# A change to a kernel

A Trainium2 kernel in raw Bass. Each change is traced through the code before it is run; then its result is given, and at the end why.

## The inputs

From the reference program:

~~~python
kernel_name = 'mk_metaformer_d1_conv_nchw256_r4_5e6be4'
~~~

The reference program's inputs, by name, type and shape:

~~~text
x: float32 [8, 64, 16, 16]
L0_conv_w_qkv: float32 [192, 64]
L0_conv_w_dw: float32 [192, 1, 5, 5]
L0_conv_w_pw: float32 [24, 8, 8]
L0_conv_w_proj: float32 [64, 128]
L0_conv_bn_gamma: float32 [64]
L0_conv_bn_beta: float32 [64]
L0_conv_bn_mean: float32 [64]
L0_conv_bn_var: float32 [64]
L0_ffn_Wg: float32 [64, 8]
L0_ffn_bg: float32 [8]
L0_ffn_W1: float32 [8, 64, 256]
L0_ffn_b1: float32 [8, 256]
L0_ffn_W2: float32 [8, 256, 64]
L0_ffn_b2: float32 [8, 64]
~~~

## The kernel

This version passes the check below. Parts that the changes do not touch are left out, as marked.

~~~python
from contextlib import ExitStack
import concourse.bass as bass
from concourse import mybir
import numpy as np
F32 = mybir.dt.float32
F32R = mybir.dt.float32r
ALU = mybir.AluOpType
ACT = mybir.ActivationFunctionType
AX = mybir.AxisListType
B, C, H, W = 8, 64, 16, 16
N = H * W
G, I = 24, 8
QKV = G * I
DY = DX = 5
PAD = DY // 2
HEADS = 16
HD = HEADS * I
HH = HD // 2
KW = HH + 1
NW = HD + HEADS
E, HID, KC = 8, 256, 2
PAIRS = B // 2
PARTS = 2
OF_PART = PAIRS // PARTS
TILES = 4
PT = TILES * 128
LN_C_EPS, LN_T_EPS, BN_EPS, ATT_EPS = 1e-6, 1e-5, 1e-5, 1e-15
# ... lines 28 to 51 left out
def build(nc, x, w_qkv, w_dw, w_pw, w_proj, vectors, wg, w1, b1, w2, b2, consts, select, out):
    ctx = ExitStack()
    with ctx:
        def sb(name, shape, dt=F32):
            return ctx.enter_context(nc.sbuf_tensor(name, shape, dt))
        def sem(name):
            return ctx.enter_context(nc.semaphore(name))
        X = sb("X", [128, 4 * N])
        CEN = sb("CEN", [128, 128])
        IDT = sb("IDT", [128, 128])
# ... lines 62 to 64 left out
        PW = sb("PW", [128, G, I])
# ... lines 66 to 69 left out
        VEC = sb("VEC", [128, 4 * C + E])
        WG = sb("WG", [128, E])
        W1 = sb("W1", [128, E * HID])
# ... lines 73 to 81 stand in the diff
        WPM = sb("WPM", [128, 1])
        WGS = sb("WGS", [128, 2, E], F32R)
        WT = sb("WT", [2 * OF_PART * E, PARTS, N])
        W1H, W1L = sb("W1H", [128, E * HID], F32R), sb("W1L", [128, E * HID], F32R)
        PWQ = sb("PWQ", [128, 3, 2, I])
        RS = sb("RS", [128, SHIFTS, 2 * 3 * DY])
        BANDS = sb("BANDS", [128, 3 * 2 * DY, SHIFTS * I])
# ... lines 89 to 98 left out
        HEADWISE = sb("HEADWISE", [128, 3 * 2 * 640 + 2 * 4 * 512])
        QP = HEADWISE[:, 0:3840].rearrange("p (q g s j t) -> p q g s j t", q=3, g=2, s=PAIRS, j=5)
        CV = HEADWISE[:, 3840:].rearrange("p (n r t) -> p n r t", n=2, r=4)
        XB = sb("XB", [128, 2, 16, C])
        XBM = sb("XBM", [128, 16])
# ... lines 104 to 107 left out
        DEN = sb("DEN", [128, 2, TILES, HEADS])
# ... lines 109 to 138 left out
        outs = XP[:, :].rearrange("p (s n) -> p s n", s=PAIRS)
        PAR = CST[:, C_PAR:C_PAR + 2]
# ... lines 141 to 153 stand in the diff
        TOKEN_BANK = 5
        GATE_BANKS = 1, 4
        QUAD = 4
        WEIGHTED, ADDED_BY_POOL = 6, 4
        x_in, dw_in = [sem("x_in_0"), sem("x_in_1")], sem("dw_in")
        cst_in, sel_in, pw_in, wq_in = sem("cst_in"), sem("sel_in"), sem("pw_in"), sem("wq_in")
        ones_made, ident_made, centre_made = sem("ones_made"), sem("ident_made"), sem("centre_made")
        vec_in, w1_in, w2_in = sem("vec_in"), sem("w1_in"), sem("w2_in")
        b1_in, b2_in, wp_in = sem("b1_in"), sem("b2_in"), sem("wp_in")
        warm_set = sem("warm_set")
        pads_set = sem("pads_set")
        pwq_made, zeros_set = sem("pwq_made"), sem("zeros_set")
        rs_ready, rs_copied = sem("rs_ready"), sem("rs_copied")
        tokens_up, stats_done = sem("tokens_up"), sem("stats_done")
        wqc_ready, wqc_copied = sem("wqc_ready"), sem("wqc_copied")
        xp_v, xp_s, xp_p = sem("xp_v"), sem("xp_s"), sem("xp_p")
        var_ready, dev1_ready, r1_ready = sem("var_ready"), sem("dev1_ready"), sem("r1_ready")
        qkv_ready, scaled_v, scaled_s = sem("qkv_ready"), sem("scaled_v"), sem("scaled_s")
# ... lines 172 to 179 stand in the diff
        sq2_wanted, sq2_ready = sem("sq2_wanted"), sem("sq2_ready")
        v2_ready, r2_ready = sem("v2_ready"), sem("r2_ready")
        xh_ready, hi_ready = sem("xh_ready"), sem("hi_ready")
        a_filled, a_read = ([sem(f"a_{k}{s}") for s in range(PAIRS)] for k in ("filled", "read"))
        b_filled, b_read = ([sem(f"b_{k}{s}") for s in range(PAIRS)] for k in ("filled", "read"))
        A_KV, A_NUM, A_ATTT, A_XT = 1, 2, 3, 4
        B_QT, B_NUM, B_PROJ = 1, 2, 3
        gate_ready, gate_read = sem("gate_ready"), sem("gate_read")
        gap_ready, exp_ready, wdn_ready = sem("gap_ready"), sem("exp_ready"), sem("wdn_ready")
        turned, wt_read, tokens_read, wt_out = sem("turned"), sem("wt_read"), sem("tokens_read"), sem("wt_out")
        wb_in = [[sem(f"wb_in_{slot}{ep}") for ep in range(E // 2)] for slot in range(2)]
        h_ready, gelu_done, w2_done, y_read = sem("h_ready"), sem("gelu_done"), sem("w2_done"), sem("y_read")
        out_ready, stored, added = sem("out_ready"), sem("stored"), sem("added")
        wh_in, weighted, biased = sem("wh_in"), sem("weighted"), sem("biased")
        v_chain = sem("v_chain")
# ... lines 195 to 220 left out
        def masked_v(s, b):
            return (VM[:, s, 0, :, b, 0:HH].rearrange("p x (h i) -> p x h i", h=8), first_half(s, 2), PAR[:, b:b + 1])
# ... lines 223 to 289 left out
        def _(pool):
            pool.memset(WARM[:, :], 0.0).then_inc(warm_set, 1)
            pool.memset(IDT[:, :], 1.0).then_inc(ones_made, 1)
            pool.wait_ge(ones_made, 1)
            pool.affine_select(out=IDT[:, :], in_=IDT[:, :], pattern=[[1, 128]], compare_op=ALU.is_equal, fill=0.0,
# ... lines 295 to 299 left out
                pool.memset(CEN[same, same], -1.0 / C).then_inc(ones_made, 1)
            pool.wait_ge(ones_made, 4)
# ... lines 302 to 312 stand in the diff
            pool.memset(QP[:, :, :, :, 4, :].rearrange("p q g s t -> p (q g s) t"), 0.0).then_inc(zeros_set, 1)
            pool.wait_ge(cst_in, 16)
            pool.tensor_copy(VM[:, :, :, :, :, HH].rearrange("p s h r b -> p (s h r) b"),
                             PAR.unsqueeze(1).broadcast_to([128, 8 * PAIRS, 2])).then_inc(ones_set, 1)
# ... lines 317 to 323 left out
            pool.wait_ge(rs_copied, 1)
            pool.wait_ge(r1_ready, 1)
# ... lines 326 to 336 stand in the diff
                for x in (0, 2):
                    pool.tensor_copy(MS[:, 4 * s + x:4 * s + x + 2, 0:HH].rearrange("p x (h i) -> p x h i", h=8),
                                     first_half(s, 0)[:, 2 - x:4 - x]).then_inc(q_first, 1)
            def deviation(s):
                pool.wait_ge(v2_ready, s + 1)
                pool.tensor_tensor(SM[:, s, 1, :], SM[:, s, 0, :], HALF[:, 0:TILES], ALU.pow).then_inc(r2_ready, 1)
            def exponential(part):
                tiles = SOFTMAX_PARTS[part]
                pool.wait_ge(gap_ready, part + 1)
                pool.tensor_tensor(GAP[:, 1, tiles], EULER[:, tiles], GAP[:, 0, tiles], ALU.pow).then_inc(exp_ready, 1)
# ... lines 347 to 354 left out
            for e in range(ADDED_BY_POOL):
# ... lines 356 to 358 left out
                pool.tensor_tensor(outs[:, s, :], outs[:, s, :], WY[:, e % 4, :], ALU.add).then_inc(added, 1)
        @block.scalar
        def _(act):
            act.dma_start(WD[:, :], w_dw[0:DX * I, :]).then_inc(dw_in, 16)
# ... lines 363 to 365 left out
            act.activation(*in_token_order(0, 3, 4), ACT.Copy).then_inc(xp_s, 1)
            act.wait_ge(x_in[1], 16)
            act.activation(*in_token_order(1, 2, 4), ACT.Copy).then_inc(xp_s, 1)
            def scale_qkv(j, h):
                act.wait_ge(qkv_ready, j // 2 + 1)
                to, of = qkv_heads(j, h)
                act.activation(to, of, ACT.Copy, scale=R1[:, j, h:h + 1]).then_inc(scaled_s, 1)
            def copy_rs():
                act.wait_ge(rs_ready, 1)
                act.activation(RS[:, :, :].rearrange("p x d -> p (x d)"), PS[:, RS_BANK, 0:SHIFTS * 2 * 3 * DY], ACT.Copy)\
                    .then_inc(rs_copied, 1)
# ... lines 377 to 385 stand in the diff
            def place_own(n, g):
                act.wait_ge(heads_turned, 2 * n + g + 1)
                act.activation(blocks(n, g, 0), head_columns(n, g), ACT.Copy, scale=CST[:, C_OWN:C_OWN + 1]).then_inc(qp_s, 1)
            def take_conv(n):
                for r in (2, 3):
                    act.wait_ge(conv_ready, 4 * n + r + 1)
                    act.activation(CV[:, n, r, :], PS[:, CONV_BANKS[n][r], :], ACT.Copy).then_inc(cv_s, 1)
            def split_high():
                act.preload_act_table(ACT.Gelu)
                act.wait_ge(w1_in, 64)
                act.activation(W1H[:, :], W1[:, :], ACT.Copy).then_inc(w_high, 1)
                act.activation(WGS[:, 0, :], WG[:, :], ACT.Copy).then_inc(w_high, 1)
# ... lines 398 to 403 stand in the diff
                    act.activation(VM[:, s, 1, :, b, 0:HH], second_half(s, 0), ACT.Copy, scale=PAR[:, b:b + 1])
                act.activation(KR[:, s, :, HH:HD], second_half(s, 1), ACT.Relu).then_inc(second_by_s, 1)
            act.wait_ge(cst_in, 16)
            for n in range(3):
                place_own(n, 0)
# ... lines 409 to 430 stand in the diff
                    act.wait_ge(b_filled[s - 2], B_NUM)
                for b in range(2):
                    i = act.activation(
                        QT[:, s % 2, b, :].rearrange("p (y q r) -> p r q y", q=4, r=4),
                        PS[:, CHAIN_BANK[s] + 1, :].rearrange("p (r q b y) -> p b r q y", r=4, q=4, b=2)[:, b],
                        ACT.Relu)
                i.then_inc(b_read[s], 1)
            def copy_attt(s):
                act.wait_ge(a_filled[s], A_ATTT)
                if s >= 2:
                    act.wait_ge(b_filled[s - 2], B_PROJ)
                act.activation(ATTT[:, s % 2, :], PS[:, CHAIN_BANK[s], :], ACT.Copy).then_inc(a_read[s], 1)
            def square_xc(s):
                act.wait_ge(sq2_wanted, s + 1)
                if s >= 2:
                    act.wait_ge(v2_ready, s - 1)
                act.activation(SQ2[:, s % 2, :, 0:C], XC2[:, s % 2], ACT.Square, scale=C ** -0.5).then_inc(sq2_ready, 1)
            def copy_xs(s):
                act.wait_ge(a_filled[s], A_XT)
                act.activation(XS[:, s, :], PS[:, CHAIN_BANK[s], :], ACT.Copy).then_inc(a_read[s], 1)
            def read_tokens(s):
                act.wait_ge(turned, s + 1)
                if s % OF_PART == 0:
                    act.activation(WT[:, s // OF_PART, :], PS[0:2 * OF_PART * E, TOKEN_BANK, N:2 * N], ACT.Copy)\
                        .then_inc(wt_read, 1)
                act.activation(outs[:, s, :], PS[:, TOKEN_BANK, 0:N], ACT.Copy).then_inc(tokens_read, 1)
            def gelu(s, e):
                for k in range(KC * e, KC * e + KC):
                    n = KC * E * s + k
                    act.wait_ge(h_ready, n + 1)
                    if n >= HRING:
# ... lines 462 to 497 stand in the diff
                    gelu(s, e)
        @block.vector
        def _(dve):
            chain = [0]
            def link(i):
                chain[0] += 1
                i.then_inc(v_chain, 1)
                dve.wait_ge(v_chain, chain[0])
# ... lines 506 to 523 left out
            dve.scalar_tensor_tensor(out=VAR1[:, 3, :], in0=VAR1[:, 1, :], scalar=1.0 / C, in1=VAR1[:, 2, :],
                                     op0=ALU.mult, op1=ALU.add).then_inc(var_ready, 1)
# ... lines 526 to 532 left out
            dve.scalar_tensor_tensor(out=R1[:, :, :].rearrange("p j h -> p (j h)"), in0=NWT[:, 2, :], scalar=1.5,
                                     in1=NWT[:, 0, :], op0=ALU.add, op1=ALU.mult).then_inc(r1_ready, 1)
            dve.wait_ge(r1_ready, 1)
            def scale_qkv(j):
                dve.wait_ge(qkv_ready, j // 2 + 1)
                to, of = qkv_heads(j, 0)
                dve.tensor_scalar(to, of, R1[:, j, 0:1], None, ALU.mult).then_inc(scaled_v, 1)
            for j in range(8):
                scale_qkv(j)
            def place_before(n, g):
                dve.wait_ge(qp_s, 2 * n + g + 1)
                dve.wait_ge(zeros_set, 1)
                dve.scalar_tensor_tensor(out=blocks(n, g, 1), in0=head_columns(n, g), scalar=CST[:, C_BEFORE:C_BEFORE + 1],
                                         in1=blocks(n, g, 1), op0=ALU.mult, op1=ALU.add).then_inc(qp_v, 1)
            def take_conv(n):
                for r in (0, 1):
                    dve.wait_ge(conv_ready, 4 * n + r + 1)
                    dve.tensor_copy(CV[:, n, r, :], PS[:, CONV_BANKS[n][r], :]).then_inc(cv_v, 1)
# ... lines 551 to 559 stand in the diff
                    dve.tensor_scalar(VM[:, s, 1, :, b, 0:HH], second_half(s, 0), PAR[:, b:b + 1], None, ALU.mult)
                dve.tensor_scalar(KR[:, s, :, HH:HD], second_half(s, 1), 0.0, None, ALU.max).then_inc(second_by_v, 1)
            def second_q(s):
                dve.wait_ge(q_placed, s + 1)
# ... lines 564 to 608 stand in the diff
                    dve.wait_ge(b_filled[s - 2], B_NUM)
                kv = PS[:, CHAIN_BANK[s], 0:2 * KW].rearrange("p (b v) -> p b v", b=2)
                own = CST[:, C_HEAD:C_HEAD + HEADS].unsqueeze(1)
                for half in range(2):
                    rows, heads = slice(HH * half, HH * half + HH), slice(8 * half, 8 * half + 8)
                    dve.tensor_tensor(KV[rows, s % 2, :, rows].rearrange("p b (h v) -> p b h v", v=I),
                                      kv[rows, :, 0:HH].rearrange("p b (h v) -> p b h v", v=I),
# ... lines 616 to 635 stand in the diff
                return PS[:, CHAIN_BANK[s] + 1, :].rearrange("p (t k c) -> p k t c", t=TILES, k=2)
            def centre(s):
                dve.wait_ge(b_filled[s], B_PROJ)
                if s >= 2:
                    dve.wait_ge(xh_ready, s - 1)
# ... lines 641 to 646 stand in the diff
                                  ALU.add).then_inc(b_read[s], 1)
            def variance(s):
                dve.wait_ge(sq2_ready, s + 1)
                dve.tensor_reduce(SM[:, s, 0, :], SQ2[:, s % 2], AX.X, ALU.add).then_inc(v2_ready, 1)
            def scale(s):
                dve.wait_ge(r2_ready, s + 1)
                dve.wait_ge(sq2_wanted, s + 1)
                if s >= 2:
                    dve.wait_ge(a_filled[s - 2], A_XT)
                dve.tensor_tensor(XHL[:, s % 2, :, 0, :].bitcast(F32R), XC2[:, s % 2],
                                  SM[:, s, 1, :].unsqueeze(2).broadcast_to([128, TILES, C]), ALU.mult).then_inc(hi_ready, 1)
            def low(s):
                dve.wait_ge(hi_ready, s + 1)
                for t in range(TILES):
                    i = dve.scalar_tensor_tensor(out=XHL[:, s % 2, t, 1, :].bitcast(F32R), in0=XC2[:, s % 2, t],
                                                 scalar=SM[:, s, 1, t:t + 1], in1=XHL[:, s % 2, t, 0, :],
                                                 op0=ALU.mult, op1=ALU.subtract)
                i.then_inc(xh_ready, 1)
            def read_gates(part):
                tiles = SOFTMAX_PARTS[part]
                count = tiles.stop - tiles.start
                dve.wait_ge(gate_ready, part + 1)
                logits = LOGITS[:, tiles, :]
                of = PS[:, GATE_BANKS[part], 0:2 * E * count].rearrange("p (t k e) -> p k t e", k=2, e=E)
                link(dve.tensor_tensor(logits, of[:, 0], VEC[:, 4 * C:4 * C + E].unsqueeze(1)
                                       .broadcast_to([128, count, E]), ALU.add))
                dve.tensor_tensor(logits, of[:, 1], logits, ALU.add).then_inc(gate_read, 1)
                dve.wait_ge(gate_read, part + 1)
            def gaps(part):
                tiles = SOFTMAX_PARTS[part]
                for t in range(tiles.start, tiles.stop):
                    i = dve.max(LARGEST[:, t, :], LOGITS[:, t, :])
                link(i)
                dve.tensor_tensor(GAP[:, 0, tiles], LARGEST[:, tiles, 1], LARGEST[:, tiles, 0],
                                  ALU.subtract).then_inc(gap_ready, 1)
# ... lines 682 to 764 left out
            def finish():
                s = PAIRS - 1
                dve.wait_ge(added, ADDED_BY_POOL)
                for e in range(ADDED_BY_POOL, WEIGHTED):
                    dve.wait_ge(y_read, E * s + e + 1)
                    link(dve.tensor_tensor(outs[:, s, :], outs[:, s, :], WY[:, e % 4, :], ALU.add))
# ... lines 771 to 817 stand in the diff
            for n in range(2, (PAIRS - 1) * E // 2):
# ... lines 819 to 827 left out
        def _(pe):
# ... lines 829 to 831 left out
            def warm_up(count, bank):
                for _ in range(count):
                    mm(bank, (0, 128), WARM[:, :], WARM[:, :], True, True)
# ... lines 835 to 859 left out
            def rs():
                pe.wait_ge(sel_in, 16)
                pe.wait_ge(dw_in, 16)
                for n in range(SHIFTS):
                    for r in range(4):
                        at = 2 * 3 * DY * n
                        i = pe.matmul(PS[32 * r:32 * r + 32, RS_BANK, at:at + 2 * 3 * DY].rearrange("p (g d) -> p g d", g=2),
# ... lines 867 to 872 stand in the diff
                        rows = slice(C * h, C * h + C)
                        i = mm(QKV_BANKS[jp][h], (QKV * (j % 2), QKV * (j % 2) + QKV),
                               pixel(j, rows), WQC[rows, :], True, True)
# ... lines 876 to 892 stand in the diff
                    for s in pairs:
                        i = pe.transpose(PS[:, TURNED_BANKS[n][g], 128 * s:128 * s + 128],
# ... lines 895 to 926 stand in the diff
                rows = slice(32 * r, 32 * r + 32)
                at = BLOCK * I * (1 - after)
                return pe.matmul(
                    PS[32 * c:32 * c + 32, CONV_BANKS[n][r], :].rearrange("p (t y) -> p t y", y=H)[:, :, y0:y1],
                    BANDS[rows, DY * (2 * q + g) + dy, at:at + BLOCK * I],
                    QP[rows, q, g, :, after:after + 4, :].rearrange("p s j (b y) -> p s (j b) y", b=2)
                    [:, :, :, y0 + dy - PAD:y1 + dy - PAD], start=first, stop=last)
# ... lines 934 to 964 stand in the diff
            turn_heads(1, (0, 2), False)
# ... lines 966 to 969 left out
            turn_heads(2, range(PAIRS), True)
# ... lines 971 to 988 stand in the diff
                    for half in (0, 1) if r % 2 == 0 else (1, 0):
                        rows = slice(HH * half, HH * half + HH)
                        i = pe.matmul(PS[rows, CHAIN_BANK[s], 0:2 * KW], KR[:, s, r, rows],
                                      VM[:, s, half, r].rearrange("p b v -> p (b v)"), start=r == 0, stop=r == 3)
                i.then_inc(a_filled[s], 1)
            def qt(s):
                pe.wait_ge(q_first, 2 * PAIRS)
                pe.wait_ge(q_added, s + 1)
                for r in range(4):
                    i = pe.transpose(PS[:, CHAIN_BANK[s] + 1, 128 * r:128 * r + 128], MS[:, 4 * s + r, 0:HD], IDT[:, :])
                i.then_inc(b_filled[s], 1)
            def num(s):
                pe.wait_ge(a_read[s], A_KV)
                pe.wait_ge(b_read[s], B_QT)
                for t in range(TILES):
                    i = mm(CHAIN_BANK[s] + t // 2, (NW * (t % 2), NW * (t % 2) + NW),
                           QT[:, s % 2, t // 2, 128 * (t % 2):128 * (t % 2) + 128], KV[:, s % 2, t // 2, :], True, True)
                    if t == 1:
                        i.then_inc(a_filled[s], 1)
                i.then_inc(b_filled[s], 1)
            def attt(s):
                pe.wait_ge(a_read[s], A_NUM)
                pe.wait_ge(b_read[s], B_NUM)
                for t in range(TILES):
                    i = pe.transpose(PS[:, CHAIN_BANK[s], 128 * t:128 * t + 128], ATT[:, s % 2, t, :], IDT[:, :])
                i.then_inc(a_filled[s], 1)
            def proj(s):
                pe.wait_ge(a_read[s], A_ATTT)
                pe.wait_ge(wps_ready, 1)
                for t in range(TILES):
                    i = mm(CHAIN_BANK[s] + 1, (128 * t, 128 * t + 128), ATTT[:, s % 2, 128 * t:128 * t + 128],
                           WPS[:, :, :].rearrange("p k c -> p (k c)"), True, True)
                i.then_inc(b_filled[s], 1)
            def xt(s):
                pe.wait_ge(xh_ready, s + 1)
                for t in range(TILES):
                    i = pe.transpose(PS[:, CHAIN_BANK[s], 128 * t:128 * t + 128],
                                     XHL[:, s % 2, t].rearrange("p k c -> p (k c)"), IDT[:, :])
                i.then_inc(a_filled[s], 1)
            def gate(part):
# ... lines 1029 to 1040 left out
            def tokens(s):
# ... lines 1042 to 1054 left out
            def first_layer(s, e):
# ... lines 1056 to 1070 left out
            def second_layer(s, e):
# ... lines 1072 to 1084 left out
                else:
                    pe.wait_ge(a_read[2], A_XT)
                    pe.wait_ge(b_read[2], B_PROJ)
# ... lines 1088 to 1093 left out
                for k, b in ((0, 0), (0, 1), (1, 1), (1, 0)):
                    i = pe.matmul(PS[C * b:C * b + C, bank, at:end],
# ... lines 1096 to 1148 stand in the diff
                tokens(s)
                for e in range(QUAD):
                    first_layer(s, e)
                for e in range(QUAD, E):
                    second_layer(s - 1, e)
                for e in range(QUAD, E):
                    first_layer(s, e)
# ... lines 1156 to 1191 left out
~~~

## The check

Each version is built for the chip and then run in the instruction-level simulator with its race detector on. The run must end, and the outputs must be finite and agree with the reference within bounds. A version can fail by a data race, a semaphore race, a deadlock, NaN or inf, wrong values, a read of memory that it has not written, or a refusal by the build. The simulator fills memory that was never written with NaN and refuses most reads of bytes that still belong to an earlier tile.

## Change 1, to the kernel above

~~~diff
--- before.py
+++ after.py
@@ -73,9 +73,10 @@
         B1 = sb("B1", [128, E * KC])
         W2 = sb("W2", [128, E * KC, C])
         B2 = sb("B2", [128, E])
-        INV = sb("INV", [128, 2, C])
         BIAS = sb("BIAS", [128, C])
-        HALF = sb("HALF", [128, C])
+        INV = sb("INV", [128, 5, C])
+        EPS2 = sb("EPS2", [128, 1])
+        HALF = sb("HALF", [128, TILES])
         EULER = sb("EULER", [128, 16])
         EPS1 = sb("EPS1", [128, 1])
         WPS = sb("WPS", [128, 2, C])
@@ -141,13 +142,13 @@
         PS = ctx.enter_context(nc.psum_tensor("PS", [128, 8, 512], F32))
         SOFTMAX_PARTS = slice(0, OF_PART * TILES), slice(OF_PART * TILES, PAIRS * TILES)
         STATS_BANKS, WQC_BANK, WARM_BANK = (0, 1, 6, 2), 7, 7
-        WARM_UPS, WARM_UPS_BEFORE_QKV, WARM_UPS_BEFORE_CONV, TILE_BANKS = 3, 6, 4, (7, 5)
+        WARM_UPS, WARM_UPS_BEFORE_CONV, TILE_BANKS = 3, 1, (7, 5)
         RS_BANK = 3
-        XT_BANKS = (6, 2)
+        XT_BANKS = (4, 5)
         QKV_BANKS = (0, 1), (2, 6), (3, 4), (5, 7)
         TURNED_BANKS = (0, 1), (2, 6), (3, 4)
         CONV_BANKS = (5, 7, 0, 1), (6, 2, 3, 4)
-        BACK_BANKS, BACK_Q_BANKS = (0, 1, 5, 7), (3, 4, 5, 2)
+        BACK_BANKS, BACK_Q_BANKS = (7, 0, 5, 4), (3, 1, 2, 3)
         CHAIN_BANK = (6, 0, 2, 4)
         H_FEW, H_MANY, FEW = (6, 7), (0, 1, 6, 7), 6
         Y_BANKS, LAST_Y_BANKS = (2, 3, 4), (2, 3, 4, 5, 6, 7, 0, 1)
@@ -172,8 +173,8 @@
         heads_turned, qp_v, qp_s = sem("heads_turned"), sem("qp_v"), sem("qp_s")
         band_p, conv_ready, cv_v, cv_s = sem("band_p"), sem("conv_ready"), sem("cv_v"), sem("cv_s")
         back_turned, q_turned, q_first, q_placed, q_added = sem("back_turned"), sem("q_turned"), sem("q_first"), sem("q_placed"), sem("q_added")
-        xt_ready, xb_ready = sem("xt_ready"), sem("xb_ready")
-        bn_guarded, inv_ready, wps_ready = sem("bn_guarded"), sem("inv_ready"), sem("wps_ready")
+        xt_ready, xb_copied, xb_ready = sem("xt_ready"), sem("xb_copied"), sem("xb_ready")
+        inv_ready, wps_ready = sem("inv_ready"), sem("wps_ready")
         w_high, w_low = sem("w_high"), sem("w_low")
         ones_set, k_first, v_first = sem("ones_set"), sem("k_first"), sem("v_first")
         second_by_v, second_by_s = sem("second_by_v"), sem("second_by_s")
@@ -302,11 +303,12 @@
             pool.affine_select(out=CEN[:, :], in_=CEN[:, :], pattern=[[1, 128]], compare_op=ALU.not_equal,
                                fill=1.0 - 1.0 / C, base=0, channel_multiplier=-1).then_inc(centre_made, 1)
             pool.memset(EPS1[:, :], LN_C_EPS).then_inc(pads_set, 1)
+            pool.memset(EPS2[:, :], BN_EPS).then_inc(pads_set, 1)
             pool.memset(HALF[:, :], -0.5).then_inc(pads_set, 1)
             pool.memset(EULER[:, :], float(np.e)).then_inc(pads_set, 1)
             pool.memset(SQ2[:, :, :, C:C + 1], LN_T_EPS).then_inc(pads_set, 1)
             pool.memset(KV[:, :, :, :], 0.0).then_inc(pads_set, 1)
-            pool.wait_ge(pads_set, 5)
+            pool.wait_ge(pads_set, 6)
             for k in range(2):
                 pool.wait_ge(x_in[k], 16)
                 pool.tensor_copy(*in_token_order(k, 2 - k, 3 - k)).then_inc(xp_p, 1)
@@ -326,11 +328,6 @@
             for n in range(3):
                 for g in range(2):
                     pool.tensor_tensor(*band_factors(2 - n, g), ALU.mult).then_inc(band_p, 1)
-            pool.wait_ge(vec_in, 16)
-            pool.tensor_scalar(INV[:, 0, :], VEC[:, 3 * C:4 * C], BN_EPS, None, ALU.add).then_inc(bn_guarded, 1)
-            pool.wait_ge(bn_guarded, 1)
-            pool.tensor_tensor(INV[:, 1, 0:C // 2], INV[:, 0, 0:C // 2], HALF[:, 0:C // 2], ALU.pow).then_inc(inv_ready, 1)
-            pool.tensor_tensor(INV[:, 1, C // 2:C], INV[:, 0, C // 2:C], HALF[:, C // 2:C], ALU.pow).then_inc(inv_ready, 1)
             pool.wait_ge(scaled_v, 8)
             pool.wait_ge(scaled_s, 8)
             for s in range(PAIRS):
@@ -377,9 +374,15 @@
             act.wait_ge(wqc_ready, 1)
             act.activation(WQC[:, :], PS[:, WQC_BANK, 0:QKV], ACT.Copy).then_inc(wqc_copied, 1)
             copy_rs()
+            def take_input(k):
+                act.wait_ge(xt_ready, k + 1)
+                act.activation(XB[:, 0, :, :].rearrange("p (h t) c -> p t h c", h=2)[:, 4 * k:4 * k + 4],
+                               PS[:, XT_BANKS[k], :].rearrange("p (t h c) -> p t h c", t=4, h=2), ACT.Copy).then_inc(xb_copied, 1)
             act.wait_ge(var_ready, 1)
-            act.wait_ge(pads_set, 5)
+            act.wait_ge(pads_set, 6)
             act.activation(DEV1[:, :], VAR1[:, 3, :], ACT.Sqrt, bias=EPS1[:, :]).then_inc(dev1_ready, 1)
+            take_input(0)
+            take_input(1)
             act.wait_ge(r1_ready, 1)
             for j in range(8):
                 scale_qkv(j, 1)
@@ -398,6 +401,10 @@
             def first_k(s):
                 act.activation(KR[:, s, :, 0:HH].rearrange("p x (h i) -> p x h i", h=8), first_half(s, 1), ACT.Relu)\
                     .then_inc(k_first, 1)
+            def first_v(s):
+                for b in range(2):
+                    to, of, mask = masked_v(s, b)
+                    act.activation(to, of, ACT.Copy, scale=mask).then_inc(v_first, 1)
             def second_heads(s):
                 act.wait_ge(back_turned, s + 1)
                 for b in range(2):
@@ -409,22 +416,19 @@
                 place_own(n, 1)
             act.wait_ge(scaled_v, 8)
             act.wait_ge(scaled_s, 8)
+            act.wait_ge(vec_in, 16)
+            act.activation(INV[:, 1, :], VEC[:, 3 * C:4 * C], ACT.Sqrt, bias=EPS2[:, :]).then_inc(inv_ready, 1)
             for s in range(PAIRS):
                 first_k(s)
             split_high()
+            for s in range(PAIRS):
+                first_v(s)
             take_conv(0)
             take_conv(1)
-            second_heads(2)
-            second_heads(3)
             def place_q(s):
                 act.wait_ge(q_turned, s + 1)
                 to, of = second_of_q(s, 0)
                 act.activation(to, of, ACT.Copy).then_inc(q_placed, 1)
-            place_q(0)
-            place_q(1)
-            second_heads(1)
-            place_q(2)
-            place_q(3)
             def relu_qt(s):
                 act.wait_ge(b_filled[s], B_QT)
                 if s >= 2:
@@ -462,36 +466,46 @@
                         act.wait_ge(w2_done, (n - HRING) // KC + 1)
                     act.activation(hidden(n), PS[:, h_bank(n), :], ACT.Gelu, bias=B1[:, k:k + 1]).then_inc(gelu_done, 1)
             act.wait_ge(b1_in, 16)
+            second_heads(1)
+            place_q(0)
+            place_q(1)
             relu_qt(0)
             relu_qt(1)
+            place_q(2)
+            place_q(3)
             copy_attt(0)
             relu_qt(2)
-            relu_qt(3)
             square_xc(0)
             copy_attt(1)
+            second_heads(3)
+            copy_xs(0)
+            square_xc(1)
+            relu_qt(3)
+            gelu(0, 0)
             copy_attt(2)
-            square_xc(1)
-            copy_xs(0)
-            gelu(0, 0)
+            copy_xs(1)
+            gelu(0, 1)
             square_xc(2)
             copy_attt(3)
-            gelu(0, 1)
-            copy_xs(1)
             gelu(0, 2)
+            gelu(0, 3)
+            gelu(0, 4)
+            copy_xs(2)
+            gelu(0, 5)
             square_xc(3)
-            gelu(0, 3)
-            copy_xs(2)
-            gelu(0, 4)
-            gelu(0, 5)
             gelu(0, 6)
             read_tokens(0)
+            gelu(0, 7)
+            gelu(1, 0)
             copy_xs(3)
-            gelu(0, 7)
-            for e in range(QUAD):
-                gelu(1, e)
+            gelu(1, 1)
+            gelu(1, 2)
             read_tokens(1)
-            for e in range(QUAD, E):
-                gelu(1, e)
+            gelu(1, 3)
+            gelu(1, 4)
+            gelu(1, 5)
+            gelu(1, 6)
+            gelu(1, 7)
             for s in (2, 3):
                 read_tokens(s)
                 for e in range(E):
@@ -551,9 +565,6 @@
             def split_low(part):
                 cols = slice(E * HID // 2 * part, E * HID // 2 * (part + 1))
                 dve.tensor_tensor(W1L[:, cols], W1[:, cols], W1H[:, cols].bitcast(F32), ALU.subtract).then_inc(w_low, 1)
-            def first_v(s):
-                for b in range(2):
-                    dve.tensor_scalar(*masked_v(s, b), None, ALU.mult).then_inc(v_first, 1)
             def second_heads(s):
                 dve.wait_ge(back_turned, s + 1)
                 for b in range(2):
@@ -564,45 +575,46 @@
                 to, of = second_of_q(s, 1)
                 dve.tensor_tensor(to, of, to, ALU.add).then_inc(q_added, 1)
             def normalisation():
-                dve.wait_ge(inv_ready, 2)
-                dve.wait_ge(vec_in, 16)
+                dve.wait_ge(inv_ready, 1)
                 dve.wait_ge(wp_in, 16)
-                link(dve.tensor_tensor(INV[:, 0, :], INV[:, 1, :], VEC[:, 0:C], ALU.mult))
-                link(dve.tensor_tensor(BIAS[:, :], VEC[:, 2 * C:3 * C], INV[:, 0, :], ALU.mult))
-                link(dve.tensor_tensor(BIAS[:, :], VEC[:, C:2 * C], BIAS[:, :], ALU.subtract))
+                var = VEC[:, 3 * C:4 * C]
+                link(dve.reciprocal(INV[:, 2, :], INV[:, 1, :]))
+                link(dve.scalar_tensor_tensor(out=INV[:, 3, :], in0=var, scalar=BN_EPS, in1=INV[:, 2, :],
+                                              op0=ALU.add, op1=ALU.mult))
+                link(dve.scalar_tensor_tensor(out=INV[:, 4, :], in0=INV[:, 3, :], scalar=-0.5, in1=INV[:, 2, :],
+                                              op0=ALU.mult, op1=ALU.mult))
+                link(dve.scalar_tensor_tensor(out=INV[:, 3, :], in0=INV[:, 4, :], scalar=1.5, in1=INV[:, 2, :],
+                                              op0=ALU.add, op1=ALU.mult))
+                link(dve.tensor_tensor(INV[:, 0, :], INV[:, 3, :], VEC[:, 0:C], ALU.mult))
+                dve.tensor_tensor(BIAS[:, :], VEC[:, 2 * C:3 * C], INV[:, 0, :], ALU.mult)
                 link(dve.tensor_tensor(WPS[:, 0, :], WP[:, :], INV[:, 0, :], ALU.mult))
+                dve.tensor_tensor(BIAS[:, :], VEC[:, C:2 * C], BIAS[:, :], ALU.subtract)
                 link(dve.tensor_reduce(WPM[:, :], WPS[:, 0, :], AX.X, ALU.add))
                 dve.scalar_tensor_tensor(out=WPS[:, 1, :], in0=WPM[:, :].broadcast_to([128, C]), scalar=-1.0 / C,
                                          in1=WPS[:, 0, :], op0=ALU.mult, op1=ALU.add).then_inc(wps_ready, 1)
             def residual():
-                for k in range(2):
-                    dve.wait_ge(xt_ready, k + 1)
-                    i = dve.tensor_tensor(
-                        XB[:, 0, :, :].rearrange("p (h t) c -> p t h c", h=2)[:, 4 * k:4 * k + 4],
-                        PS[:, XT_BANKS[k], :].rearrange("p (t h c) -> p t h c", t=4, h=2),
-                        BIAS[:, :].unsqueeze(1).unsqueeze(1).broadcast_to([128, 4, 2, C]), ALU.add)
-                    i.then_inc(xb_ready, 1)
+                dve.wait_ge(xb_copied, 2)
+                dve.tensor_tensor(XB[:, 0, :, :], XB[:, 0, :, :], BIAS[:, :].unsqueeze(1).broadcast_to([128, 16, C]), ALU.add)\
+                    .then_inc(xb_ready, 1)
             def centred_residual():
-                dve.wait_ge(xb_ready, 2)
+                dve.wait_ge(xb_ready, 1)
                 link(dve.tensor_reduce(XBM[:, :], XB[:, 0, :, :], AX.X, ALU.add))
-                link(dve.scalar_tensor_tensor(out=XB[:, 1, :, :], in0=XBM[:, :].unsqueeze(2).broadcast_to([128, 16, C]),
-                                              scalar=-1.0 / C, in1=XB[:, 0, :, :], op0=ALU.mult, op1=ALU.add))
+                dve.scalar_tensor_tensor(out=XB[:, 1, :, :], in0=XBM[:, :].unsqueeze(2).broadcast_to([128, 16, C]),
+                                         scalar=-1.0 / C, in1=XB[:, 0, :, :], op0=ALU.mult, op1=ALU.add).then_inc(xb_ready, 1)
             dve.wait_ge(cst_in, 16)
             for n in range(3):
                 place_before(n, 0)
                 place_before(n, 1)
             dve.wait_ge(scaled_s, 8)
-            for s in range(PAIRS):
-                first_v(s)
+            normalisation()
+            residual()
             dve.wait_ge(w_high, 2)
             split_low(0)
             split_low(1)
             dve.tensor_tensor(WGS[:, 1, :], WG[:, :], WGS[:, 0, :].bitcast(F32), ALU.subtract).then_inc(w_low, 1)
             take_conv(0)
-            normalisation()
+            centred_residual()
             take_conv(1)
-            second_heads(0)
-            residual()
             def read_kv(s):
                 dve.wait_ge(a_filled[s], A_KV)
                 if s >= 2:
@@ -616,20 +628,22 @@
                                       own[rows, :, heads].unsqueeze(3).broadcast_to([HH, 2, 8, I]), ALU.mult)
                 dve.tensor_tensor(KV[:, s % 2, :, HD:NW], kv[:, :, HH:KW].broadcast_to([128, 2, HEADS]),
                                   own.broadcast_to([128, 2, HEADS]), ALU.mult).then_inc(a_read[s], 1)
-            def attend(s):
+            def quotients_of(s):
+                return PS[:, CHAIN_BANK[s]:CHAIN_BANK[s] + 2, 0:2 * NW].rearrange("p k (t v) -> p k t v", t=2)
+            def reciprocals(s):
                 dve.wait_ge(a_filled[s], A_NUM)
                 dve.wait_ge(b_filled[s], B_NUM)
-                nd = PS[:, CHAIN_BANK[s]:CHAIN_BANK[s] + 2, 0:2 * NW].rearrange("p k (t v) -> p k t v", t=2)
-                link(dve.tensor_scalar(DEN[:, 0, :, :].rearrange("p (k t) h -> p k t h", k=2), nd[:, :, :, HD:NW],
+                link(dve.tensor_scalar(DEN[:, 0, :, :].rearrange("p (k t) h -> p k t h", k=2), quotients_of(s)[:, :, :, HD:NW],
                                        ATT_EPS, None, ALU.add))
                 link(dve.reciprocal(DEN[:, 1, :, :].rearrange("p t h -> p (t h)"),
                                     DEN[:, 0, :, :].rearrange("p t h -> p (t h)")))
+            def divide(s):
                 if s >= 2:
                     dve.wait_ge(a_filled[s - 2], A_ATTT)
                 for k, read in enumerate((a_read[s], b_read[s])):
                     dve.tensor_tensor(
                         ATT[:, s % 2, 2 * k:2 * k + 2, :].rearrange("p t (h v) -> p t h v", v=I),
-                        nd[:, k, :, 0:HD].rearrange("p t (h v) -> p t h v", v=I),
+                        quotients_of(s)[:, k, :, 0:HD].rearrange("p t (h v) -> p t h v", v=I),
                         DEN[:, 1, 2 * k:2 * k + 2, :].unsqueeze(3).broadcast_to([128, 2, HEADS, I]), ALU.mult)\
                         .then_inc(read, 1)
             def projected(s):
@@ -641,6 +655,7 @@
                 dve.tensor_tensor(XC2[:, s % 2], projected(s)[:, 1], XB[:, 1, TILES * s:TILES * s + TILES, :], ALU.add)\
                     .then_inc(sq2_wanted, 1)
             def whole(s):
+                dve.wait_ge(b_filled[s], B_PROJ)
                 dve.tensor_tensor(X2[:, 2 * s:2 * s + 2].rearrange("p h b c -> p b h c"),
                                   projected(s)[:, 0].rearrange("p (b h) c -> p b h c", b=2),
                                   XB[:, 0, TILES * s:TILES * s + TILES, :].rearrange("p (b h) c -> p b h c", b=2),
@@ -771,47 +786,53 @@
                 dve.wait_ge(w2_done, E * PAIRS)
                 bank, at, end = y_part(s, WEIGHTED)
                 dve.tensor_tensor(outs[:, s, :], PS[:, bank, at:end], outs[:, s, :], ALU.add).then_inc(out_ready, 1)
+            second_heads(0)
             second_q(0)
+            second_heads(2)
             second_q(1)
             read_kv(0)
+            read_kv(1)
+            reciprocals(0)
+            divide(0)
             second_q(2)
             second_q(3)
-            centred_residual()
-            read_kv(1)
-            attend(0)
-            read_kv(2)
-            attend(1)
+            reciprocals(1)
+            divide(1)
+            dve.wait_ge(xb_ready, 2)
             centre(0)
             whole(0)
             variance(0)
-            attend(2)
-            read_kv(3)
+            read_kv(2)
             scale(0)
             low(0)
             centre(1)
+            reciprocals(2)
+            variance(1)
+            divide(2)
+            read_kv(3)
+            scale(1)
             whole(1)
-            attend(3)
-            variance(1)
+            low(1)
+            reciprocals(3)
+            divide(3)
+            whole(2)
             centre(2)
-            whole(2)
-            scale(1)
-            low(1)
+            read_gates(0)
             variance(2)
-            centre(3)
-            whole(3)
+            gaps(0)
             scale(2)
             low(2)
-            read_gates(0)
-            gaps(0)
-            variance(3)
+            whole(3)
+            centre(3)
             places(0)
             softmax(0)
+            variance(3)
             scale(3)
             low(3)
-            dve.wait_ge(b2_in, 32)
             read_gates(1)
             gaps(1)
             places(1)
+            dve.wait_ge(b2_in, 32)
             combine(0, 0)
             combine(0, 1)
             softmax(1)
@@ -867,6 +888,12 @@
                                       SEL[:, I * (SHIFTS - 1 - n):I * (SHIFTS - 1 - n) + BLOCK * I],
                                       WD[:, :].rearrange("k (g r d) -> k r g d", g=2, r=4)[:, r], start=True, stop=True)
                 i.then_inc(rs_ready, 1)
+            def turn_input():
+                for t in range(8):
+                    i = pe.transpose(PS[:, XT_BANKS[t // 4], 128 * (t % 4):128 * (t % 4) + 128],
+                                     X[:, 128 * t:128 * t + 128], IDT[:, :])
+                    if t % 4 == 3:
+                        i.then_inc(xt_ready, 1)
             def qkv(jp):
                 for j in (2 * jp, 2 * jp + 1):
                     for h in (0, 1) if j % 2 == 0 else (1, 0):
@@ -876,17 +903,18 @@
                 i.then_inc(qkv_ready, 1)
             pe.wait_ge(ident_made, 1)
             turn_tokens(0)
-            warm_up(1, WARM_BANK)
             turn_tokens(1)
             centre_weights()
             rs()
-            warm_up(WARM_UPS_BEFORE_QKV, TILE_BANKS[1])
+            turn_input()
             pe.wait_ge(wqc_copied, 1)
             pe.wait_ge(stats_done, 2)
             qkv(0)
             qkv(1)
             pe.wait_ge(rs_copied, 1)
+            pe.wait_ge(xb_copied, 1)
             qkv(2)
+            pe.wait_ge(xb_copied, 2)
             qkv(3)
             def turn_heads(n, pairs, last):
                 for g in range(2):
@@ -895,32 +923,26 @@
                                          MSQ[:, s, 2 - n, 4 * g:4 * g + 4].rearrange("p h x i -> p (h x i)"), IDT[:, :])
                     if last:
                         i.then_inc(heads_turned, 1)
-            def turn_back():
-                pe.wait_ge(cv_v, 2)
-                pe.wait_ge(cv_s, 2)
-                for s in range(PAIRS):
-                    for r in range(4):
-                        i = pe.transpose(PS[:, BACK_BANKS[s], :].rearrange("p (x k r o) -> p r k x o", x=4, k=4, r=4)[:, r],
-                                         CV[:, 0, r, 128 * s:128 * s + 128], IDT[:, :])
-                    i.then_inc(back_turned, 1)
-            def turn_back_q():
-                pe.wait_ge(cv_v, 4)
-                pe.wait_ge(cv_s, 4)
-                for s in range(PAIRS):
-                    if s == 2:
-                        pe.wait_ge(second_by_s, 1)
-                    if s == 3:
-                        pe.wait_ge(xb_ready, 2)
-                    for r in range(4):
-                        i = pe.transpose(PS[:, BACK_Q_BANKS[s], :].rearrange("p (x k r o) -> p r k x o", x=4, k=4, r=4)[:, r],
-                                         CV[:, 1, r, 128 * s:128 * s + 128], IDT[:, :])
-                    i.then_inc(q_turned, 1)
-            def turn_input():
-                for t in range(8):
-                    i = pe.transpose(PS[:, XT_BANKS[t // 4], 128 * (t % 4):128 * (t % 4) + 128],
-                                     X[:, 128 * t:128 * t + 128], IDT[:, :])
-                    if t % 4 == 3:
-                        i.then_inc(xt_ready, 1)
+            def turn_back(s):
+                if s == 0:
+                    pe.wait_ge(cv_v, 2)
+                    pe.wait_ge(cv_s, 2)
+                if BACK_BANKS[s] == CONV_BANKS[1][3]:
+                    pe.wait_ge(cv_s, 4)
+                for r in range(4):
+                    i = pe.transpose(PS[:, BACK_BANKS[s], :].rearrange("p (x k r o) -> p r k x o", x=4, k=4, r=4)[:, r],
+                                     CV[:, 0, r, 128 * s:128 * s + 128], IDT[:, :])
+                i.then_inc(back_turned, 1)
+            def turn_back_q(s):
+                if s == 0:
+                    pe.wait_ge(cv_v, 4)
+                    pe.wait_ge(cv_s, 4)
+                if s == 3:
+                    pe.wait_ge(q_added, 1)
+                for r in range(4):
+                    i = pe.transpose(PS[:, BACK_Q_BANKS[s], :].rearrange("p (x k r o) -> p r k x o", x=4, k=4, r=4)[:, r],
+                                     CV[:, 1, r, 128 * s:128 * s + 128], IDT[:, :])
+                i.then_inc(q_turned, 1)
             LINES = (PAD, 0, 1, 3, 4)
             def tap(n, r, c, q, g, after, dy, first, last):
                 y0, y1 = max(0, PAD - dy), min(H, H + PAD - dy)
@@ -934,31 +956,34 @@
             def conv_vk():
                 taps = [(after, dy) for dy in LINES for after in (0, 1)]
                 pe.wait_ge(band_p, 4)
+                pe.wait_ge(qp_v, 1)
+                for r in range(3):
+                    tap(0, r, 0, 2, 0, *taps[0], True, False)
                 pe.wait_ge(qp_v, 2)
-                for m in (0, 1):
+                tap(0, 3, 0, 2, 0, *taps[0], True, False)
+                for c, m in ((1, 0), (0, 1), (1, 1), (0, 2)):
                     for r in range(4):
-                        for c in (0, 1):
-                            tap(0, r, c, 2, c, *taps[m], m == 0, False)
+                        tap(0, r, c, 2, c, *taps[m], m == 0, False)
                 pe.wait_ge(qp_v, 4)
                 for m in (0, 1):
-                    for r in range(4):
-                        for c in (2, 3):
+                    for c in (2, 3):
+                        for r in range(4):
                             tap(0, r, c, 1, c - 2, *taps[m], m == 0, False)
                 for m in range(2, len(taps)):
-                    for r in range(4):
-                        for c in range(4):
+                    for c in range(1 if m == 2 else 0, 4):
+                        for r in range(4):
                             i = tap(0, r, c, 2 - c // 2, c % 2, *taps[m], False, m == len(taps) - 1)
-                        if m == len(taps) - 1:
-                            i.then_inc(conv_ready, 1)
+                            if c == 3 and m == len(taps) - 1:
+                                i.then_inc(conv_ready, 1)
             def conv_q():
                 pe.wait_ge(band_p, 6)
                 pe.wait_ge(qp_v, 6)
                 for m, dy in enumerate(LINES):
-                    for r in range(4):
-                        for c in range(4):
+                    for c in range(4):
+                        for r in range(4):
                             i = tap(1, r, c, 0, c % 2, c // 2, dy, m == 0, m == DY - 1)
-                        if m == DY - 1:
-                            i.then_inc(conv_ready, 1)
+                            if c == 3 and m == DY - 1:
+                                i.then_inc(conv_ready, 1)
             pe.wait_ge(scaled_v, 4)
             pe.wait_ge(scaled_s, 4)
             turn_heads(0, (0, 2), False)
@@ -971,18 +996,14 @@
             warm_up(WARM_UPS_BEFORE_CONV, TILE_BANKS[1])
             conv_vk()
             conv_q()
-            turn_back()
-            pe.wait_ge(cv_v, 4)
-            turn_input()
-            turn_back_q()
             def kv(s):
                 pe.wait_ge(k_first, PAIRS)
                 pe.wait_ge(v_first, 2 * PAIRS)
                 pe.wait_ge(ones_set, 1)
-                if s == 0:
-                    pe.wait_ge(second_by_v, 1)
+                if s in (0, 2):
+                    pe.wait_ge(second_by_v, s // 2 + 1)
                 else:
-                    pe.wait_ge(second_by_s, (3, 1, 2)[s - 1])
+                    pe.wait_ge(second_by_s, s // 2 + 1)
                 if s >= 2:
                     pe.wait_ge(q_added, PAIRS)
                 for r in range(4):
@@ -1096,53 +1117,62 @@
                                   W2[:, KC * e + k, :], hidden(KC * (E * s + e) + k)[:, N * b:N * b + N],
                                   start=begins and k == 0, stop=ends and k == KC - 1)
                 i.then_inc(w2_done, 1)
+            turn_back(0)
+            turn_back(1)
+            turn_back(2)
+            turn_back_q(0)
+            turn_back_q(1)
             kv(0)
-            pe.wait_ge(second_by_s, 2)
             qt(0)
             kv(1)
-            pe.wait_ge(xb_ready, 2)
             qt(1)
             num(0)
-            kv(2)
+            turn_back_q(2)
+            turn_back_q(3)
+            turn_back(3)
             num(1)
             attt(0)
             qt(2)
+            proj(0)
+            attt(1)
+            kv(2)
+            proj(1)
+            num(2)
             qt(3)
-            proj(0)
-            num(2)
-            attt(1)
+            xt(0)
             kv(3)
-            proj(1)
+            first_layer(0, 0)
             attt(2)
             num(3)
-            xt(0)
+            first_layer(0, 1)
+            xt(1)
             proj(2)
-            first_layer(0, 0)
+            gate(0)
             attt(3)
-            first_layer(0, 1)
+            first_layer(0, 2)
+            first_layer(0, 3)
             proj(3)
-            xt(1)
-            first_layer(0, 2)
-            gate(0)
-            first_layer(0, 3)
-            xt(2)
             first_layer(0, 4)
             first_layer(0, 5)
+            xt(2)
             first_layer(0, 6)
             for e in range(QUAD):
                 second_layer(0, e)
             tokens(0)
-            xt(3)
             first_layer(0, 7)
             first_layer(1, 0)
+            xt(3)
+            first_layer(1, 1)
             gate(1)
-            for e in range(1, QUAD):
-                first_layer(1, e)
+            first_layer(1, 2)
+            tokens(1)
+            first_layer(1, 3)
+            first_layer(1, 4)
             for e in range(QUAD, E):
                 second_layer(0, e)
-            tokens(1)
-            for e in range(QUAD, E):
-                first_layer(1, e)
+            first_layer(1, 5)
+            first_layer(1, 6)
+            first_layer(1, 7)
             for e in range(QUAD):
                 second_layer(1, e)
             for s in (2, 3):
~~~

### Trace

1. Hunks in order.
 - Buffers: INV grows to 5 rows, EPS2 is new, HALF shrinks to TILES columns.
 - Banks: XT_BANKS becomes (4,5), BACK_BANKS (7,0,5,4), BACK_Q_BANKS (3,1,2,3); warm-up counts fall.
 - Semaphores: xb_copied is new, bn_guarded is gone.
 - Pool: EPS2 memset, pads_set count 6, the INV power block removed.
 - ACT: take_input, first_v, Sqrt into INV, a new order of second_heads, place_q, copies and gelu.
 - DVE: first_v removed, normalisation by Newton step, residual on XB, attend split into reciprocals and divide, new order.
 - PE: turn_input moved before qkv, turn_back and turn_back_q taken per pair, conv tap order changed, kv waits changed, chain order changed.

2. Pool and INV. The memsets before the wait that increment pads_set are EPS1, EPS2, HALF, EULER, SQ2 and KV, which is six. ACT waits `act.wait_ge(pads_set, 6)` before either bias is read. HALF is still read as `HALF[:, 0:TILES]`, which fits. INV row 1 is written by the Sqrt after `vec_in`, and DVE waits `inv_ready` 1. Rows 2, 3, 4, 3 and 0 are each linked before the next read. With r = 1/sqrt(var+eps), row 4 is -0.5(var+eps)r², and row 3 becomes (1.5 + row 4)r, a correct Newton step. The unlinked BIAS product is followed by a linked WPS instruction on the same engine before BIAS is read again, so the wait on the later instruction covers it on a strict-FIFO engine.

3. Input transposes. turn_input fills banks 4 and 5; take_input reads them and adds to xb_copied. `qkv(2)` writes banks 3 and 4 after xb_copied 1, `qkv(3)` writes 5 and 7 after xb_copied 2. `residual` waits xb_copied 2. xb_ready reaches 1 in residual and 2 in centred_residual, both before `dve.wait_ge(xb_ready, 2)` on DVE. These close.

4. Convolution order. For r = 0..2 the first taps of c = 0 go to banks 5, 7 and 0 after qp_v 1; bank 0 is TURNED_BANKS[0][0], whose last reader is place_before(0,0). Bank 1 (r = 3) waits qp_v 2. The (c, m) list covers c = 0 for m = 1, 2 and c = 1 for m = 0, 1; the later loop starts m = 2 at c = 1. Each tap appears once. Each c is its own quadrant, so the start flags do not clear one another.

5. Counts of the second heads. DVE does pairs 0 and 2, ACT does 1 and 3. kv(0) waits second_by_v 1, kv(2) 2, kv(1) second_by_s 1, kv(3) 2. They match.

6. Bank reuse, pair by pair. Chains use banks (6,7), (0,1), (2,3), (4,5).
 - turn_back(0..2) writes 7, 0, 5 after cv_v 2 and cv_s 2, which cover conv 0. turn_back(3) writes bank 4 after cv_s 4.
 - kv(0) writes bank 6 after cv_v 4. qt(0) writes bank 7 after kv(0)'s wait on second_by_v 1.
 - kv(1) writes bank 0 after second_by_s 1; qt(1) writes bank 1 after q_added 2, which is the reader of q pair 1.
 - turn_back_q(3) rewrites bank 3 after `pe.wait_ge(q_added, 1)`; second_q(0) itself waits q_placed 1, so both readers of pair 0 are done.
 - kv(3) writes bank 4 after second_by_s 2; qt(3) writes bank 5 after kv(2)'s second_by_v 2.

7. qt(2) and bank 3. Bank 3 now holds q pair 3, since `BACK_BANKS, BACK_Q_BANKS = (7, 0, 5, 4), (3, 1, 2, 3)`. Its readers are place_q(3) on ACT and second_q(3) on DVE, through second_of_q, whose body is left out; the turned bank is the only data that q_turned announces. qt(2) writes `PS[:, CHAIN_BANK[s] + 1, ...]`, which is bank 2 + 1 = 3, all 512 columns. Is it held until q_added 4? Its only waits are `pe.wait_ge(q_first, 2 * PAIRS)` and `pe.wait_ge(q_added, s + 1)`, here 3. That proves only that second_q(2) ended.

8. Do earlier PE waits supply the rest? PE order is turn_back_q(2), turn_back_q(3), turn_back(3), num(1), attt(0), qt(2), proj(0), attt(1), kv(2). The wait `if s >= 2: pe.wait_ge(q_added, PAIRS)` sits in kv(2), now after qt(2); in the earlier order kv(2) came first, and bank 3 then held pair 0. turn_back(3) waits cv_s 4. num(1) waits read_kv(1) and relu_qt(1), which ACT issues before place_q(2) and place_q(3). attt(0) waits divide(0), which DVE issues before second_q(2) and second_q(3). None implies place_q(3) or second_q(3).

9. Timing. DVE issues second_q(2), whose completion gives q_added 3, then second_q(3), which reads bank 3 into MS. PE on q_added 3 starts four transposes into bank 3. ACT's place_q(3) may also still be reading. The PSUM page of the Trainium skill says a TensorE write and a ScalarE or VectorE read of one bank and quadrant at once is an error the hardware does not arbitrate. The write and the reads are unordered.

10. Deadlock. ACT: place_q(3) needs turn_back_q(3), whose own wait is q_added 1. copy_attt(0) needs attt(0), which needs divide(0). copy_attt(1) precedes second_heads(3), which precedes copy_xs(0); PE's xt(0) needs low(0), after read_kv(2), which needs kv(2), whose second_by_v 2 and q_added 4 come earlier on DVE. kv(3) needs second_by_s 2, met before copy_xs(0). centre(1) needs proj(1), fed by copy_attt(1). relu_qt(3) follows square_xc(1), fed by centre(1). No cycle appears up to the gates; the bodies of gate, tokens and the layers are left out.

11. Weighing. Buffers, constants, counts and the chain order hold together where printed. The one fault is bank 3: qt(2) overwrites pair 3's turned queries with only q_added 3 awaited. It exists on any schedule, since no semaphore path orders it, and the detector is met before any value comparison. The forecast is a data race.

Verdict before the run: it fails with a data race (chance of passing: 6 in 100).

### Result

The version failed with a data race.

~~~text
PsumBankConflict: PSUM bank conflict (core 0): PE WRITE(PS) and the earlier Activation READ(PS) both use PSUM bank 3, partitions 0-31, and nothing orders them: the earlier instruction is Activation instruction #53 and engine PE is only synchronized with Activation instructions through #52.
Prior Instruction I-279 : ACT Activation wait:S[q_turned]>=4 out=[dt.float32@MS_set+4672:[[6144, 128], [384, 4], [1, 64]]] in=[dt.float32@PS_set+1536:[[4096, 128], [128, 4], [1, 64]], 0, 1, 0] func=ActivationFunctionType.Copy  update:S[q_placed]++1
Current Instruction I-1465 :  PE Matmult wait:S[q_added]>=3 out=[dt.float32@PS_set+1536:[[4096, 128], [1, 128]]] in=[dt.float32@IDT_set:[[128, 128], [1, 128]], dt.float32@MS_set+3072:[[6144, 128], [1, 128]]] start_tensor_calc=True stop_tensor_calc=True is_transpose=True tile_size=(128, 128) tile_position=(0, 0) 
~~~

## Trying a fix

Step 7 found this: I-1465 is the first transpose of `qt(2)`, writing bank 3 after `q_added` 3, while I-279 is `place_q(3)`, reading that bank. The repair must make `qt(2)` wait for `q_added` 4, which covers both readers.

~~~diff
--- before.py
+++ after.py
@@ -1015,5 +1015,5 @@
             def qt(s):
                 pe.wait_ge(q_first, 2 * PAIRS)
-                pe.wait_ge(q_added, s + 1)
+                pe.wait_ge(q_added, PAIRS if s >= 2 else s + 1)
                 for r in range(4):
                     i = pe.transpose(PS[:, CHAIN_BANK[s] + 1, 128 * r:128 * r + 128], MS[:, 4 * s + r, 0:HD], IDT[:, :])
~~~

`second_q(3)` waits for `q_placed` 4 before it gives `q_added` 4, so the new count orders both reads of bank 3 before `qt(2)`. No cycle arises: `turn_back_q(3)`, `place_q(3)` and `second_q(3)` need nothing from `qt(2)` or later PE work. `qt(0)` and `qt(1)` keep their counts. The remaining risk is a second fault in the reordered later chain, where the bodies of gate, tokens and the layers are left out. Chance of passing: 80 in 100.

The patched version passed the check.

The run confirms that waiting for `q_added` 4 in `qt(2)` orders both readers of bank 3, and that the later chain the forecast left open raised no second fault; the patched version was not run on a chip. The patch cures the fault and keeps the rest of the change. It gives up only `qt(2)` starting before `second_q(3)` ends. The count for `qt(3)` stays 4, and no other printed place needs mending.

## Why change 1 failed

A quadrant of a PSUM bank may be rewritten only after every reader of its old data has ended. The rule is in the message and in the Trainium skill's PSUM page: a TensorE write meeting a ScalarE read of one bank and quadrant is a hardware error with wrong data.

Before the change bank 3 held pair 0 and pair 3 stood in bank 2; kv(2), with its wait for PAIRS, also preceded qt(2). A chip could raise that error and give wrong data too (not run).

The trace in hindsight. Steps 7 and 8 decided it and hold. Step 9 named the Activation read as possibly "still reading", which is the read that the message gives. Step 7 rested on the left-out body of second_of_q for which bank place_q(3) reads; the message confirms it with PS offset 1536, which is 3 · 512. Step 10 left the gate, token and layer bodies open; the patched version, which differs only in qt's wait, ended its run, so in that run they held no deadlock. The second reader, second_q(3), is unordered by the code as well, though the message names only the Activation read.

To carry over. When a change moves data to another PSUM bank or reorders the PE stream, recheck for each bank that the next writer's own wait, or a wait that still stands before it on its engine, covers every reader of the old data. A wait that used to come from an earlier call, such as that in kv(2), may now come too late.
